# A change to a kernel

A Trainium2 kernel in raw Bass. Each change is traced through the code before it is run; then its result is given, and at the end why.

## The inputs

From the reference program:

~~~python
kernel_name = 'mk_audio_tower_d2_tok_audfeat256_r4_43ecfc'
~~~

The reference program's inputs, by name, type and shape:

~~~text
x: float32 [32, 750, 64]
L0_tok_score_proj: float32 [64, 1]
L0_attn_ln_gamma: float32 [64]
L0_attn_ln_beta: float32 [64]
L0_attn_Wq: float32 [64, 64]
L0_attn_bq: float32 [64]
L0_attn_Wk: float32 [64, 64]
L0_attn_bk: float32 [64]
L0_attn_Wv: float32 [64, 64]
L0_attn_bv: float32 [64]
L0_attn_Wpos: float32 [64, 64]
L0_attn_u_bias: float32 [4, 16]
L0_attn_v_bias: float32 [4, 16]
L0_attn_Wout: float32 [64, 64]
L0_attn_bout: float32 [64]
L0_ffn_gate_w: float32 [64, 8]
L0_ffn_gate_b: float32 [8]
L0_ffn_W1: float32 [8, 64, 128]
L0_ffn_b1: float32 [8, 128]
L0_ffn_W2: float32 [8, 128, 64]
L0_ffn_b2: float32 [8, 64]
L1_attn_x_r: float32 [8, 2048, 64]
L1_attn_y: float32 [8, 2048, 64]
L1_attn_W_in: float32 [64, 64]
L1_attn_b_in: float32 [64]
L1_attn_W_slice: float32 [8, 64]
L1_attn_b_slice: float32 [64]
L1_attn_temperature: float32 [1, 8, 1, 1]
L1_attn_W_q: float32 [8, 8]
L1_attn_b_q: float32 [8]
L1_attn_W_k: float32 [8, 8]
L1_attn_b_k: float32 [8]
L1_attn_W_v: float32 [8, 8]
L1_attn_b_v: float32 [8]
L1_attn_W_out: float32 [64, 64]
L1_attn_b_out: float32 [64]
L1_ffn_hl_w: float32 [4, 16, 64]
L1_ffn_hl_b: float32 [4, 16]
L1_ffn_wq: float32 [4, 4, 16, 16]
L1_ffn_wk: float32 [4, 16, 16]
L1_ffn_wv: float32 [4, 16, 16]
L1_ffn_gate_w: float32 [4, 4, 64]
L1_ffn_gate_b: float32 [4, 4]
L1_ffn_ln_g: float32 [16]
L1_ffn_ln_b: float32 [16]
L1_ffn_fc1_w: float32 [16, 16]
L1_ffn_fc1_b: float32 [16]
L1_ffn_fc2_w: float32 [16, 16]
L1_ffn_fc2_b: float32 [16]
L1_ffn_fnorm_g: float32 [16]
L1_ffn_fnorm_b: float32 [16]
L1_ffn_fgate_w: float32 [4, 64]
~~~

## The kernel

This version passes the check below. Parts that the changes do not touch are left out, as marked.

~~~python
from contextlib import ExitStack
import numpy as np
import concourse.bass as bass
from concourse import mybir
F32 = mybir.dt.float32
BF16 = mybir.dt.bfloat16
ALU = mybir.AluOpType
ACT = mybir.ActivationFunctionType
AX = mybir.AxisListType.X
NB = 32
N_IN = 750
S = N_IN // 2
D = 64
TP = 125
# ... lines 15 to 18 left out
HS, DS, G = 8, 8, 64
PS = HS // 2
DS1 = DS + 1
HE, EE, DH2 = 4, 4, 16
QE = HE * EE
# ... lines 24 to 28 left out
class Pack:
    def __init__(self):
        self.parts, self.at, self.width = [], {}, 0
# ... lines 32 to 72 left out
    last = np.zeros((TP, NT, H0))
# ... lines 74 to 118 left out
def weight_layout(w):
# ... lines 120 to 162 left out
    k.add("b2", np.tile(m["b2"], (3, 1)))
# ... lines 164 to 189 left out
    for n in range(HE):
        rows = slice(n * DH2, (n + 1) * DH2)
        for e in range(EE):
# ... lines 193 to 196 left out
    gw = z(128, EE, HE * EE)
    for n in range(HE):
        for e in range(EE):
            gw[32 * n:32 * n + DH2, e, n * EE:(n + 1) * EE] = l["gate_w"][n, :, e * DH2:(e + 1) * DH2].T
# ... lines 201 to 212 left out
class Tally:
    def __init__(self, sem):
        self.sem, self.base, self.n = sem, 0, 0
# ... lines 216 to 218 left out
    def wait(self, eng):
        eng.wait_ge(self.sem, self.base + self.n)
# ... lines 221 to 223 left out
def wait(eng, sem, value):
    if not isinstance(value, int) or value > 0:
        eng.wait_ge(sem, value)
# ... lines 227 to 245 left out
def alive(b, n):
    return not isinstance(b, int) or 0 <= b < n
class Core:
    def __init__(self, nc, ctx, packs, nb):
        self.nc, self.nb = nc, nb
        fpack, bpack, wpack = packs
        self.sb = lambda name, shape, dt=F32: ctx.enter_context(nc.sbuf_tensor(name, shape, dt))
        self.sem = lambda name: nc.alloc_semaphore(name=name)
        self.fc = self.sb("fconst", [128, fpack.width])
        self.bc = self.sb("bconst", [128, bpack.width], BF16)
        self.wc = self.sb("weights", [128, wpack.width])
        self.F = lambda name: fpack.view(self.fc, name)
        self.B = lambda name: bpack.view(self.bc, name)
        self.W = lambda name: wpack.view(self.wc, name)
        self.bank = ctx.enter_context(nc.psum_tensor("psum", [128, 8, 512], F32))
        self.h = self.sb("h_all", [TP, nb, NT * D])
        self.half = self.sb("minus_half", [TP, 4 * NT])
def score_tokens(k, x_dram, fpack_dram, bpack_dram, wpack_dram, s_dram, t):
    nc, nb = k.nc, k.nb
# ... lines 265 to 274 left out
    with ExitStack() as ctx:
        xs = ctx.enter_context(nc.sbuf_tensor("x_chunks", [TP, 2, chunk, D], F32))
        prod = ctx.enter_context(nc.sbuf_tensor("prod", [TP, chunk, D], F32))
        s_rows = ctx.enter_context(nc.sbuf_tensor("s_rows", [128, 2, TP], F32))
        block = ctx.enter_context(nc.Block())
# ... lines 280 to 295 left out
        def _(dve):
            own = Tally(dve_own)
            nc.vector.memset(k.half[:], -0.5).then_inc(half_set, 1)
            own.link(dve, nc.vector.memset(t.xT[:], 0.0))
            own.up(nc.vector.memset(t.xT[D:D + 2], 1.0))
            own.up(nc.vector.memset(t.xn[:, :, D:], 0.0))
            own.up(nc.vector.memset(t.ctx[:, :, D:], 0.0))
            own.up(nc.vector.memset(t.RW[:], 0.0))
            own.up(nc.vector.memset(t.maxT[:], 0.0))
# ... lines 305 to 356 left out
class SelectAttend:
    def __init__(self, k, ctx):
        nb = k.nb
        sb = lambda name, shape, dt=F32: ctx.enter_context(k.nc.sbuf_tensor(name, shape, dt))
        self.x = sb("x_tokens", [TP, 2, CI, D])
        self.score = sb("score", [TP, nb * CI])
        self.gate = sb("gate", [TP, nb * CI])
        self.s_row = sb("s_row", [TP, 2, N_IN])
        self.s_loc = sb("s_loc", [TP, CI])
        self.xg = sb("x_gated", [TP, CI, D])
        self.counted = sb("counted", [TP, N_IN], BF16)
        self.rank = sb("rank", [TP, CI])
        self.hot = sb("one_hot", [TP, CI, S])
        self.h_new = sb("h_new", [TP, NT * D])
        self.stats = sb("stats", [TP, NT, 6])
        self.mv = sb("mean_var", [TP, NT, 2])
        self.rstd = sb("rstd", [TP, NT])
        self.xn = sb("xn", [TP, NT, 128])
        self.xT = sb("xT", [96, 2, S + 1])
        self.RW = sb("RW", [96, 2, H0 * D])
        self.rot = sb("rot", [128, 4, S])
        self.Q = sb("Q", [128, 2 * H0, 2, S])
        self.K = sb("K", [128, 2, H0, S])
        self.q_tok = sb("q_tok", [TP, NT, D])
        self.v_aug = sb("v_aug", [TP, 2, NT, 128])
        self.v_next = sb("v_next", [TP, 2, NT, D])
        self.qk = sb("qk_next", [TP, NT, D])
        self.s_next = sb("s_next", [TP, NT, H0])
        self.mx = sb("mx", [TP, NT, H0])
        self.neg_max = sb("neg_max", [TP, NT, 96], BF16)
        self.maxT = sb("maxT", [96, 2, S], BF16)
        self.e_next = sb("e_next", [TP, 2, NT * H0])
        self.E = sb("E", [TP, 3, 2, 500])
        self.cT = sb("cT", [128, S])
        self.e_v = sb("e_v", [TP, NT * H0, DH])
        self.den = sb("den", [TP, NT, H0])
        self.ctx = sb("ctx", [TP, NT, 128])
        self.ctxT = sb("ctxT", [96, S])
    def Qb(self, par):
        return self.Q[:, par * H0:(par + 1) * H0]
def select_attend(k, t, x_dram, s_dram):
    nc, nb, F, B, W, bank = k.nc, k.nb, k.F, k.B, k.W, k.bank
    sem = lambda n: k.sem("a_" + n)
    row_loaded, x_loaded, ranked, hot_ready, gathered, h_copied = map(sem, ("row_loaded", "x_loaded", "ranked", "hot", "gathered", "h_copied"))
    var_ready, rstd_ready, xn_ready, x_turned, xT_ready = map(sem, ("var", "rstd", "xn", "x_turned", "xT"))
# ... lines 402 to 404 left out
    m_ready, m_free, e_ready, e_done, pv_done = map(sem, ("m_ready", "m_free", "e_ready", "e_done", "pv_done"))
    neg_ready, neg_turned, maxT_ready, snext_ready, enext_ready = map(sem, ("neg", "neg_turned", "maxT", "snext", "enext"))
    cT_ready, ctx_turned, tok_ready, ctx_ready, ctxT_turned, ctxT_ready, out_ready, out_added = map(
        sem, ("cT", "c_turned", "tok", "ctx", "ctx_turned", "ctxT", "out", "out_added"))
# ... lines 409 to 411 left out
    def k_unit(jt):
        return ((0, TP * jt, 0, TP * (NT - jt)), (1, 0, TP * (NT - jt), TP * (jt + 1)))
# ... lines 414 to 416 left out
    with nc.Block() as block:
# ... lines 418 to 432 left out
        def _(pe):
            def project(b, par):
                xT = t.xT[:, par, :]
# ... lines 436 to 443 left out
                x = xT[:, 0:S]
                full = lambda bk: bank[:, bk, 0:S]
                tile = lambda it: xT[:, it * TP:(it + 1) * TP]
                after = lambda it: xT[:, it * TP + 1:(it + 1) * TP + 1]
# ... lines 448 to 455 left out
            def scores_for_exp(b, par, n):
                jt, hp = pairs[n]
                if n == 0:
                    pe.wait_ge(maxT_ready, b + 1)
                wait(pe, e_done, b * 6 + n)
                for i in range(2):
                    h = 2 * hp + i
                    out = bank[0:TP, 4 + i, :]
                    key = t.K[0:rows(h), par, h, jt * TP:(jt + 1) * TP]
                    for part, q0, c0, cols in k_unit(jt):
                        nc.tensor.matmul(out[:, c0:c0 + cols], key, t.Qb(par)[0:rows(h), h, part, q0:q0 + cols],
                                         start=part == 0, stop=False, skip_group_check=True)
                        nc.tensor.matmul(out[:, c0:c0 + cols], B("pick_head")[:, h, :], t.maxT[:, par, q0:q0 + cols],
                                         start=False, stop=False, skip_group_check=True)
                    nc.tensor.matmul(out[:, 0:TP], B("ident_b")[0:TP, 0:TP], B("m_low_k"),
                                     start=False, stop=False, skip_group_check=True)
                    w = TP if jt == 0 else 2 * TP
                    last = nc.tensor.matmul(out[:, 4 * TP - w:4 * TP], B("ident_b")[0:TP, 0:TP],
                                            B("m_up_k")[:, 2 * TP - w:], start=False, stop=True, skip_group_check=True)
                last.then_inc(e_ready, 1)
            def scores_for_max(b, par, n):
                it, hp = pairs[n]
                if n == 0:
                    pe.wait_ge(Q_rows, (b + 1) * 2)
                    pe.wait_ge(pa_free, b * 5 + 5)
                wait(pe, m_free, b * 6 + n)
                for i in range(2):
                    h = 2 * hp + i
                    out = bank[0:TP, 6 + i, :]
                    for part, j0, c0, cols in q_unit(it):
                        nc.tensor.matmul(out[:, c0:c0 + cols], t.Qb(par)[0:rows(h), h, part, it * TP:(it + 1) * TP],
                                         t.K[0:rows(h), par, h, j0:j0 + cols],
                                         start=part == 0, stop=False, skip_group_check=True)
                    nc.tensor.matmul(out[:, it * TP:(it + 1) * TP], B("ident_b")[0:TP, 0:TP], B("m_low_q"),
                                     start=False, stop=False, skip_group_check=True)
                    w = TP if it == NT - 1 else 2 * TP
                    c0 = TP * (it + 1)
                    last = nc.tensor.matmul(out[:, c0:c0 + w], B("ident_b")[0:TP, 0:TP], B("m_up_q")[:, 0:w],
                                            start=False, stop=True, skip_group_check=True)
                last.then_inc(m_ready, 1)
            def weigh_values(b, par, n):
                jt, hp = pairs[n]
                pe.wait_ge(e_done, b * 6 + n + 1)
                if n == 0:
                    wait(pe, out_added, b)
                for part, q0, c0, cols in k_unit(jt):
                    for i in range(2):
                        h = 2 * hp + i
                        last = nc.tensor.matmul(bank[32 * h:32 * h + 32, 3, q0:q0 + cols],
                                                t.v_aug[:, par, jt, 32 * h:32 * h + 32],
                                                t.E[:, n % 3, i, c0:c0 + cols],
                                                start=(jt == 0 and part == 0), stop=(jt == NT - 1 and part == 1),
                                                skip_group_check=True)
                last.then_inc(pv_done, 1)
            def finish(b):
                pe.wait_ge(cT_ready, b + 1)
                for it in range(NT):
                    last = nc.tensor.transpose(bank[0:TP, 3, it * 128:(it + 1) * 128],
                                               t.cT[:, it * TP:(it + 1) * TP], F("ident"))
                last.then_inc(ctx_turned, 1)
                pe.wait_ge(ctx_ready, b + 1)
                for it in range(NT):
                    last = nc.tensor.transpose(bank[:, 3, it * TP:(it + 1) * TP], t.ctx[:, it, :],
# ... lines 519 to 525 left out
            def turn_max(b):
                pe.wait_ge(neg_ready, b + 1)
                wait(pe, pa_free, b * 5 + 5)
                for it in range(NT):
                    last = nc.tensor.matmul(bank[0:96, 2, it * TP:(it + 1) * TP], t.neg_max[:, it, :],
                                            B("ident_b")[0:TP, 0:TP], start=True, stop=True)
                last.then_inc(neg_turned, 1)
            def gather(b, par):
# ... lines 534 to 542 left out
                for it in range(NT):
                    last = nc.tensor.transpose(bank[:, 0, it * TP:(it + 1) * TP], t.xn[:, it, :],
                                               F("ident")[0:TP, 0:TP])
                last.then_inc(x_turned, 1)
            def step(r, par):
                b1, b2 = r - 1, r - 2
                if alive(b1, nb):
                    if not isinstance(b1, int) or b1 > 0:
                        pe.wait_ge(maxT_ready, b1)
                    project(b1, 1 - par)
                for n in range(6):
                    if alive(b2, nb):
                        scores_for_exp(b2, par, n)
                    if alive(b1, nb):
                        scores_for_max(b1, 1 - par, n)
                    if alive(b2, nb) and n:
                        weigh_values(b2, par, n - 1)
                if alive(b2, nb):
                    weigh_values(b2, par, 5)
                    finish(b2)
                if alive(b1, nb):
                    turn_max(b1)
# ... lines 565 to 568 left out
        def _(dve):
# ... lines 570 to 597 left out
            def negate_max(b):
                dve.wait_ge(m_free, b * 6 + 6)
                own.link(dve, nc.vector.tensor_tensor(t.mx[:], t.mx[:], t.s_next[:], ALU.max))
                wait(dve, neg_turned, b)
                nc.vector.tensor_scalar(t.neg_max[:, :, 0:H0], t.mx[:], -1.0, None, ALU.mult).then_inc(neg_ready, 1)
                dve.wait_ge(neg_ready, b + 1)
# ... lines 604 to 624 left out
            def finish(b, par):
# ... lines 626 to 638 left out
                for it in range(NT):
                    heads = slice(it * H0, (it + 1) * H0)
                    last = nc.vector.tensor_tensor(t.ctx[:, it, 0:D].rearrange("p (h d) -> p h d", h=H0), t.e_v[:, heads, :],
# ... lines 642 to 647 left out
            def receive(b):
# ... lines 649 to 661 left out
                for it in range(NT):
                    last = nc.vector.tensor_scalar(t.xn[:, it, 0:D], t.h_new[:, it * D:(it + 1) * D],
# ... lines 664 to 686 left out
        def _(act):
            def projections(b, par):
                n = b * 5
                wait(act, e_ready, (b - 1) * 6)
                for p in range(2):
                    dst = (t.K[:, par], t.Qb(par))
                    for i in range(2):
                        act.wait_ge(pa_ready, n + 2 * p + i + 1)
                        for h in (2 * p, 2 * p + 1):
                            at = D if h % 2 == 0 else 0
                            src = bank[at:at + 32, 2, 0:S]
                            if i == 0:
                                last = nc.scalar.copy(t.K[at:at + 32, par, h, :], src)
                            else:
                                last = nc.scalar.copy(t.Qb(par)[at:at + 32, h, :, :],
# ... lines 702 to 705 left out
                nc.scalar.copy(flat3(t.v_aug[:, par]), bank[0:TP, 2, 0:NT * 128]).then_inc(pa_free, 1)
            def exponentials(b, n):
                act.wait_ge(e_ready, b * 6 + n + 1)
                wait(act, pv_done, b * 6 + n - 2)
                nc.scalar.activation(t.E[:, n % 3], bank[0:TP, 4:6, 0:4 * TP], ACT.Exp,
                                     scale=float(D) ** -0.5).then_inc(e_done, 1)
            def finish(b):
                act.wait_ge(pv_done, b * 6 + 6)
                wait(act, ctx_turned, b)
                nc.scalar.copy(t.cT[:], bank[:, 3, 0:S]).then_inc(cT_ready, 1)
                act.wait_ge(ctxT_turned, b + 1)
                wait(act, out_ready, b)
                nc.scalar.copy(t.ctxT[0:D, :], bank[0:D, 3, 0:S]).then_inc(ctxT_ready, 1)
            def keep_max(b, par):
                act.wait_ge(neg_turned, b + 1)
                wait(act, e_ready, (b - 1) * 6)
                nc.scalar.copy(t.maxT[:, par, :], bank[0:96, 2, 0:S]).then_inc(maxT_ready, 1)
# ... lines 723 to 726 left out
            def receive(b, par):
                act.wait_ge(x_turned, b + 1)
                wait(act, pv_ready, (b - 1) * 6)
                nc.scalar.activation(t.xT[0:D, par, 0:S], bank[0:D, 0, 0:S], ACT.Identity, bias=W("beta"),
                                     scale=W("gamma")).then_inc(xT_ready, 1)
            def step(r, par):
# ... lines 733 to 735 left out
                if alive(b2, nb):
                    for n in range(6):
                        exponentials(b2, n)
# ... lines 739 to 745 left out
        def _(pool):
            own = Tally(own_pool)
            def rotations(b, par):
                wait(pool, e_ready, (b - 1) * 6)
# ... lines 750 to 763 left out
            def step(r, par):
                if alive(r - 1, nb):
                    rotations(r - 1, 1 - par)
                if alive(r, nb):
# ... lines 768 to 775 stand in the diff
        self.carry = sb("carry", [TP, 1])
        self.h, self.stats, self.mv = sb("h_loc", [TP, NT * D]), sb("stats", [TP, NT, 6]), sb("mean_var", [TP, NT, 2])
        self.rstd, self.xn, self.xT = sb("rstd", [TP, NT]), sb("xn", [TP, NT, 128]), sb("xT", [96, 2, S])
        self.copied, self.summed, self.var, self.root = sem("copied"), sem("summed"), sem("var"), sem("root")
        self.root_own, self.applied, self.turned, self.kept = sem("root_own"), sem("applied"), sem("turned"), sem("kept")
    def clear(self, dve, own):
        nc = self.k.nc
        own.link(dve, nc.vector.memset(self.xT[:], 0.0))
        own.up(nc.vector.memset(self.xT[D:D + 1], 1.0))
        own.up(nc.vector.memset(self.xn[:, :, D:], 0.0))
# ... lines 786 to 790 left out
        for it in range(NT):
# ... lines 792 to 795 left out
        for it in range(NT):
# ... lines 797 to 804 left out
    def apply(self, dve, b):
# ... lines 806 to 809 left out
        for it in range(NT):
            last = nc.vector.tensor_scalar(self.xn[:, it, 0:D], self.h[:, it * D:(it + 1) * D], self.mv[:, it, 0:1],
                                           self.rstd[:, it:it + 1], ALU.subtract, ALU.mult)
        last.then_inc(self.applied, 1)
    def turn(self, pe, b):
# ... lines 815 to 821 stand in the diff
        nc, k = self.k.nc, self.k
# ... lines 823 to 829 stand in the diff
        sb = lambda name, shape, dt=F32: ctx.enter_context(nc.sbuf_tensor("x_" + name, shape, dt))
        sem = lambda n: k.sem("x_" + n)
        norm = Norm(k, ctx, "xn_")
# ... lines 833 to 846 left out
        block = ctx.enter_context(nc.Block())
        @block.tensor
        def _(pe):
            pe.wait_ge(cleared, 1)
            def up(b, par, e):
                n = b * NE + e
                if e == 0:
                    pe.wait_ge(norm.kept, b + 1)
                    pe.wait_ge(cw_kept, b + 1)
                wait(pe, gelu_done, n - 1)
                nc.tensor.matmul(bank[:, 2 + e % 2, 0:S], W("w1")[:, e, :], norm.xT[:, par, :], start=True,
# ... lines 858 to 869 left out
            def gate(b, par):
                pe.wait_ge(norm.kept, b + 1)
                wait(pe, cw_kept, b)
                for it in range(NT):
                    last = nc.tensor.matmul(bank[0:TP, 1, it * NE:(it + 1) * NE], norm.xT[:, par, it * TP:(it + 1) * TP],
# ... lines 875 to 889 left out
                    last = nc.tensor.matmul(bank[0:TP, 7, it * D:(it + 1) * D], partsTf[:, par, cols], W("b2"),
                                            start=False, stop=True, skip_group_check=True)
# ... lines 892 to 910 left out
        def _(act):
# ... lines 912 to 916 left out
            def keep_weights(b, par):
                act.wait_ge(cw_turned, b + 1)
                wait(act, spread, (b - 1) * NE)
                nc.scalar.copy(partsT[0:3 * NE, par, :], bank[0:3 * NE, 1, 0:S])
                wait(act, out_ready, b - 1)
                nc.scalar.copy(partsTf[:, par, :], bank[0:3 * NE, 1, 0:S]).then_inc(cw_kept, 1)
            def step(r, par):
# ... lines 924 to 929 left out
                if alive(b, nb):
                    act.wait_ge(down, b * NE + NE)
                    wait(act, out_ready, b)
                    nc.scalar.copy(yT[:], bank[:, 6, 0:S]).then_inc(y_kept, 1)
# ... lines 934 to 1005 left out
def slices(k):
    nc, nb, F, B, W, bank = k.nc, k.nb, k.F, k.B, k.W, k.bank
    R = HS * DS1
    with ExitStack() as ctx:
        sb = lambda name, shape, dt=F32: ctx.enter_context(nc.sbuf_tensor("s_" + name, shape, dt))
        sem = lambda n: k.sem("s_" + n)
        norm = Norm(k, ctx, "sn_")
        WL, MB, rtemp = sb("WL", [96, HS * G]), sb("MB", [R, R]), sb("rtemp", [96, HS])
        top, neg, maxT = sb("top", [TP, NT * HS]), sb("neg", [TP, NT, 96], BF16), sb("maxT", [96, S], BF16)
        E, ET = sb("E", [TP, NT, HS * G]), sb("ET", [128, 2, PS, S])
# ... lines 1016 to 1022 left out
        t_ready, l_ready, topped, neg_ready, max_turned, max_kept = map(
# ... lines 1024 to 1033 left out
        block = ctx.enter_context(nc.Block())
        tile = lambda v, par, it: v[:, par, it * TP:(it + 1) * TP]
        @block.tensor
        def _(pe):
# ... lines 1038 to 1043 left out
            def logits(b, par):
                pe.wait_ge(norm.kept, b + 1)
                wait(pe, tok_ready, b)
                for it in range(NT):
                    last = nc.tensor.matmul(bank[0:TP, 1, it * D:(it + 1) * D], tile(norm.xT, par, it), W("w_in"),
# ... lines 1049 to 1051 left out
                for it in range(NT):
                    last = nc.tensor.matmul(bank[0:TP, 2 + it, :], tile(norm.xT, par, it), WL[:], start=True,
                                            stop=False, skip_group_check=True)
                    last.then_inc(l_ready, 1)
            def turn_max(b):
                pe.wait_ge(neg_ready, b + 1)
                wait(pe, eT_done, b * PS)
                for it in range(NT):
                    last = nc.tensor.matmul(bank[0:96, 6, it * TP:(it + 1) * TP], neg[:, it, :],
                                            B("ident_b")[0:TP, 0:TP], start=True, stop=True)
                last.then_inc(max_turned, 1)
            def less_max(b):
                pe.wait_ge(max_kept, b + 1)
                for it in range(NT):
                    last = nc.tensor.matmul(bank[0:TP, 2 + it, :], maxT[:, it * TP:(it + 1) * TP], B("pick_slices"),
                                            start=False, stop=True, skip_group_check=True)
                last.then_inc(lm_ready, 1)
            def turned_logits(b, par, p):
                wait(pe, eT_done, b * PS + p - 1)
                cols = slice(p * 128, (p + 1) * 128)
                nc.tensor.matmul(bank[:, 6 + p % 2, 0:S], WL[:, cols], norm.xT[:, par, 0:S], start=True, stop=False,
                                 skip_group_check=True)
                nc.tensor.matmul(bank[:, 6 + p % 2, 0:S], B("pick_slices")[:, cols], maxT[:], start=False, stop=True,
# ... lines 1075 to 1129 left out
            def step(r, par):
# ... lines 1131 to 1136 left out
                if one_:
                    turn_max(b1)
# ... lines 1139 to 1163 left out
        def _(act):
            def keep_max(b):
                act.wait_ge(max_turned, b + 1)
                wait(act, g_ready, b * PS)
                nc.scalar.copy(maxT[:], bank[0:96, 6, 0:S]).then_inc(max_kept, 1)
# ... lines 1169 to 1176 left out
            def keep_projected(b):
                act.wait_ge(kqv_ready, b + 1)
                wait(act, o_ready, b)
                nc.scalar.copy(kq[:], bank[0:R, 5, 0:128])
                nc.scalar.copy(vals[:], bank[:, 5, 128:128 + PS * DS]).then_inc(kq_kept, 1)
# ... lines 1182 to 1188 left out
            def step(r, par):
# ... lines 1190 to 1204 left out
                if two:
                    act.wait_ge(eA_turned, b2 + 1)
                    wait(act, o_ready, b2)
                    nc.scalar.copy(EAT[:], bank[:, 5, :]).then_inc(eAT_kept, 1)
                if alive(r, nb):
                    norm.keep(act, r, par, [(g_ready, (r - 1) * PS)])
                if two:
                    act.wait_ge(att_turned, b2 + 1)
                    wait(act, res_ready, b2)
                    nc.scalar.copy(attT[0:D, :], bank[0:D, 5, 0:S]).then_inc(attT_kept, 1)
            rounds(act, step, 2, own_x[1], nb)
        @block.vector
        def _(dve):
# ... lines 1218 to 1239 left out
            def maxima(b):
                for it in range(NT):
                    dve.wait_ge(l_ready, b * NT + it + 1)
                    wait(dve, neg_ready, b)
# ... lines 1244 to 1248 left out
                nc.vector.tensor_scalar(neg[:, :, 0:HS], top[:].rearrange("p (t h) -> p t h", t=NT), -1.0, None,
                                        ALU.mult).then_inc(neg_ready, 1)
# ... lines 1251 to 1347 left out
def first_heads(k, res):
    nc, W, bank = k.nc, k.W, k.bank
    with ExitStack() as ctx:
        norm = Norm(k, ctx, "f_")
        ready, read, own_dve = k.sem("f_ready"), k.sem("f_read"), k.sem("f_own_dve")
        block = ctx.enter_context(nc.Block())
# ... lines 1354 to 1367 left out
        def _(pe):
            for b in range(HE):
                norm.turn(pe, b)
                pe.wait_ge(norm.kept, b + 1)
                wait(pe, read, b)
                for it in range(NT):
                    last = nc.tensor.matmul(bank[0:TP, 1, it * DH2:(it + 1) * DH2],
                                            norm.xT[:, b % 2, it * TP:(it + 1) * TP],
# ... lines 1376 to 1380 left out
                norm.keep(act, b, b % 2, [(ready, b - 1)])
def query_experts(k, res, qk_dram, out):
# ... lines 1383 to 1388 stand in the diff
    RS = len(q_parts) * DH2
# ... lines 1390 to 1396 stand in the diff
        rest = sb("rest", [128, NP, S])
        Q, K = sb("Q", [RS, 3, QE, S], BF16), sb("K", [RS, 3, HE, S], BF16)
        v_aug, nz = sb("v_aug", [TP, 3, NT, 128]), sb("nz", [128, 3, S])
        top, neg, maxT = sb("top", [TP, NT, QE]), sb("neg", [TP, NT, 96], BF16), sb("maxT", [96, S], BF16)
        E, cT = sb("E", [TP, 4, 512]), sb("cT", [128, EE, S])
        FW = HE * VS + QE
        tok = sb("tok", [TP, NT * EE, FW])
        gsel = sb("gsel", [128, EE, FW])
        rs, gp, gl = sb("rs", [TP, NT * EE, HE]), sb("gp", [TP, NT * EE, QE]), sb("gl", [TP, NT, QE])
        gtop, gex, gsum = sb("gtop", [TP, NT * HE]), sb("gex", [TP, NT * HE, EE]), sb("gsum", [TP, NT * HE])
        wt, wc = sb("wt", [TP, NT, EE, HE]), sb("wc", [TP, NT * EE, D])
# ... lines 1408 to 1415 left out
        folded, set_up, p_ready, nz_ready, nz_done, v_kept = map(sem, ("folded", "set_up", "p", "nz", "nz_done", "v_kept"))
        hi_done, rest_ready, parts_done, parts_stored, stacked = map(sem, ("hi", "rest", "parts", "parts_stored", "stacked"))
        m_ready, m_read, neg_ready, neg_turned, maxT_kept = map(sem, ("m", "m_read", "neg", "neg_turned", "maxT"))
        e_ready, e_done, v_done, c_kept = map(sem, ("e", "e_done", "v_done", "c_kept"))
        sel_ready, sel_read, g_ready, gex_done, sq_ready, sq_done, vs_ready, root_done = map(
# ... lines 1421 to 1423 left out
        fo_ready, fo_turned, foT_kept, fl_ready, fs_ready, fex_done, h_ready, stored = map(
            sem, ("fo", "fo_turned", "foT", "fl", "fs", "fex", "h", "stored"))
# ... lines 1426 to 1432 stand in the diff
        def _(sp):
            rows_of = qk_dram.rearrange("(a d) p i s -> p d a i s", d=DH2)
            keys_of = qk_dram.rearrange("(h a d) p i s -> a p i d h s", a=2, d=DH2)
            def stack(b, par):
# ... lines 1437 to 1439 left out
                wait(sp, e_ready, (b - 2) * NU)
# ... lines 1441 to 1458 left out
        def _(pe):
# ... lines 1460 to 1463 left out
            pe.wait_ge(set_up, 1)
            def project(b, i):
# ... lines 1466 to 1473 stand in the diff
                    nc.tensor.matmul(bank[:, 1, 0:S], WH[:, i, :], x, start=True, stop=True).then_inc(p_ready, 1)
                elif i == NP:
# ... lines 1476 to 1486 left out
            def scores_for_max(b, par, n):
                e, u = divmod(n, UE)
                back, heads, cols = units[u]
                it = NT - 1 - back
                out = bank[0:TP, 6 + n % 2, :]
                wait(pe, m_read, b * NU + n - 1)
                for i, h in enumerate(heads):
                    nc.tensor.matmul(out[:, i * cols:(i + 1) * cols], Q[:, par, h * EE + e, it * TP:(it + 1) * TP],
                                     K[:, par, h, 0:cols], start=i == 0, stop=False, skip_group_check=True)
                mask(out, heads, cols, cols - TP, "m_low_q").then_inc(m_ready, 1)
            def scores_for_exp(b, par, n):
                e, u = divmod(n, UE)
                jt, heads, cols = units[u]
                out = bank[0:TP, 4 + n % 2, :]
                if n == 0:
                    pe.wait_ge(maxT_kept, b + 1)
                wait(pe, e_done, b * NU + n - 1)
                for i, h in enumerate(heads):
                    nc.tensor.matmul(out[:, i * cols:(i + 1) * cols], K[:, par, h, jt * TP:(jt + 1) * TP],
                                     Q[:, par, h * EE + e, jt * TP:S], start=i == 0, stop=False, skip_group_check=True)
                    nc.tensor.matmul(out[:, i * cols:(i + 1) * cols], B("pick_query")[:, h * EE + e, :], maxT[:, jt * TP:S],
                                     start=False, stop=False, skip_group_check=True)
                mask(out, heads, cols, 0, "m_low_k").then_inc(e_ready, 1)
            def weigh_values(b, par, n):
                e, u = divmod(n, UE)
# ... lines 1512 to 1526 stand in the diff
                last.then_inc(neg_turned, 1)
            def tail(b, n):
                if n < NT:
                    if n == 0:
                        pe.wait_ge(c_kept, (b + 1) * EE)
                        wait(pe, fs_ready, b)
                    wait(pe, sel_read, b * NT + n)
                    for e in range(EE):
# ... lines 1535 to 1560 stand in the diff
                                                W("fgate"), start=True, stop=True)
                    last.then_inc(fl_ready, 1)
            def step(r, par):
# ... lines 1564 to 1589 stand in the diff
            def first_part(b, i):
                act.wait_ge(p_ready, b * (NP + 1) + i + 1)
                if i == 0:
                    wait(act, parts_stored, b * 16)
                nc.scalar.copy(parts[:, 0, i, :], bank[:, 1, 0:S]).then_inc(hi_done, 1)
            def keep_values(b, par):
                act.wait_ge(p_ready, (b + 1) * (NP + 1))
                wait(act, v_done, (b - 2) * NU)
                nc.scalar.copy(flat3(v_aug[:, par]), bank[0:TP, 1, 0:NT * 128]).then_inc(v_kept, 1)
            def exponentials(b, n):
                jt, heads, cols = units[n % UE]
                act.wait_ge(e_ready, b * NU + n + 1)
                wait(act, v_done, b * NU + n - 3)
                used = slice(0, len(heads) * cols)
                nc.scalar.activation(E[:, n % 4, used], bank[0:TP, 4 + n % 2, used], ACT.Exp).then_inc(e_done, 1)
            def tail(b, n):
                if n < NT:
                    act.wait_ge(sel_ready, b * NT + n + 1)
                    if n == 0:
                        wait(act, sq_ready, 2 * b)
                    nc.scalar.copy(tok[:, n * EE:(n + 1) * EE, :],
                                   bank[0:TP, 3, 0:EE * FW].rearrange("p (e f) -> p e f", e=EE)).then_inc(sel_read, 1)
# ... lines 1612 to 1639 stand in the diff
                    if alive(r, nb):
                        if m == 2:
                            norm.keep(act, r, 0, [(nz_ready, r)])
                        if m in (4, 6, 8):
# ... lines 1644 to 1653 stand in the diff
            own = Tally(own_dve)
            norm.clear(dve, own)
            for v in (neg, fx, fo, zeros):
# ... lines 1657 to 1666 left out
            own.up(nc.vector.tensor_copy(gsel[:, :, 0:HE * VS], F("sel").rearrange("p (o d) -> p o d", o=1)
                                         .to_broadcast((128, EE, HE * VS))))
# ... lines 1669 to 1672 left out
            own.link(dve, nc.vector.memset(WH[D:D + 1, NP, :].rearrange("p (n d) -> p n d", n=HE)[:, :, DH2:VS], 1.0))
            nc.vector.memset(norm.carry[:], 0.0).then_inc(set_up, 1)
            def maxima(b, n):
# ... lines 1676 to 1681 stand in the diff
                nc.vector.tensor_reduce(dst, src, AX, ALU.max).then_inc(m_read, 1)
            def negate_max(b):
                dve.wait_ge(m_read, (b + 1) * NU)
                wait(dve, neg_turned, b)
                nc.vector.tensor_scalar(neg[:, :, 0:QE], top[:], -1.0, None, ALU.mult).then_inc(neg_ready, 1)
            def normalise_start(b, i):
                own.link(dve, nc.vector.tensor_reduce(mean[:], y[:], AX, ALU.add))
                nc.vector.scalar_tensor_tensor(y[:], mean[:].rearrange("p (a o) -> p a o", o=1)
                                               .to_broadcast((TP, NT * HE, DH2)), -1.0 / DH2, y[:],
                                               ALU.mult, ALU.add).then_inc(sq_ready, 1)
# ... lines 1692 to 1701 left out
            def tail(b, par, n):
                if n == 3:
# ... lines 1704 to 1706 left out
                    own.link(dve, nc.vector.tensor_tensor(
                        gp[:].rearrange("p a (h e) -> p a h e", h=HE),
                        tok[:, :, HE * VS:].rearrange("p a (h e) -> p a h e", h=HE),
                        rs[:].rearrange("p a (h o) -> p a h o", o=1).to_broadcast((TP, NT * EE, HE, EE)), ALU.mult))
# ... lines 1711 to 1714 left out
                    nc.vector.tensor_tensor(heads, heads, gtop[:].rearrange("p (a o) -> p a o", o=1)
                                            .to_broadcast((TP, NT * HE, EE)), ALU.subtract).then_inc(g_ready, 1)
                if n == 4:
# ... lines 1718 to 1720 left out
                    own.link(dve, nc.vector.tensor_tensor(gex[:], gex[:], gsum[:].rearrange("p (a o) -> p a o", o=1)
                                                          .to_broadcast((TP, NT * HE, EE)), ALU.mult))
                    own.link(dve, nc.vector.tensor_tensor(wt[:], gex[:].rearrange("p (t h) e -> p t e h", t=NT),
                                                          rs[:].rearrange("p (t e) h -> p t e h", t=NT), ALU.mult))
                    own.link(dve, nc.vector.tensor_tensor(
# ... lines 1726 to 1728 left out
                        .to_broadcast((TP, NT * EE, HE, DH2)), ALU.mult))
                    own.link(dve, nc.vector.tensor_reduce(by_tile(y[:]), wc[:].rearrange("p (t e) f -> p t f e", t=NT),
                                                          AX, ALU.add))
                    own.link(dve, nc.vector.tensor_tensor(by_tile(y[:]), by_tile(y[:]), res[:], ALU.add))
# ... lines 1733 to 1763 stand in the diff
                    own.link(dve, nc.vector.reciprocal(fs[:], fs[:]))
                    own.link(dve, nc.vector.tensor_tensor(l3, l3, fs[:].rearrange("p (t o) -> p t o", o=1)
# ... lines 1766 to 1778 left out
                                        ALU.subtract).then_inc(rest_ready, 1)
            def step(r, par):
# ... lines 1781 to 1790 stand in the diff
                        tail(b3, par, m)
# ... lines 1792 to 1800 stand in the diff
                if alive(b2, nb):
                    keep_context(b2, (par - 2) % 3, EE - 1)
                if alive(b1, nb):
                    negate_max(b1)
# ... lines 1805 to 1811 stand in the diff
            own = Tally(own_pool)
            def other_parts(b, i):
                pool.wait_ge(rest_ready, b * NP + i + 1)
                own.link(pool, nc.gpsimd.tensor_tensor(parts[:, 1, i, :], rest[:, i, :], zeros[:], ALU.add))
                nc.gpsimd.tensor_tensor(parts[:, 2, i, :], rest[:, i, :], parts[:, 1, i, :],
                                        ALU.subtract).then_inc(parts_done, 1)
            def step(r, par):
# ... lines 1819 to 1828 stand in the diff
                    take_root(b, 1)
            def take_root(b, i):
# ... lines 1831 to 1839 left out
def tower(nc, nb, x, fpack, bpack, wpack, packs, s_dram, qk_dram, out):
    with ExitStack() as ctx:
        k = Core(nc, ctx, packs, nb)
# ... lines 1843 to 1866 left out
    nb = x.shape[0]
# ... lines 1868 to 1873 left out
~~~

## The check

Each version is built for the chip and then run in the instruction-level simulator with its race detector on. The run must end, and the outputs must be finite and agree with the reference within bounds. A version can fail by a data race, a semaphore race, a deadlock, NaN or inf, wrong values, a read of memory that it has not written, or a refusal by the build. The simulator fills memory that was never written with NaN and refuses most reads of bytes that still belong to an earlier tile.

## Change 1, to the kernel above

~~~diff
--- before.py
+++ after.py
@@ -768,8 +768,9 @@
                     normalise(r)
             rounds(pool, step, 2, own, nb)
 class Norm:
-    def __init__(self, k, ctx, phase):
+    def __init__(self, k, ctx, phase, bank=0):
         nc = k.nc
+        self.bank = k.bank[:, bank]
         sb = lambda name, shape, dt=F32: ctx.enter_context(nc.sbuf_tensor(phase + name, shape, dt))
         sem = lambda n: k.sem(phase + n)
         self.k = k
@@ -815,7 +816,7 @@
         nc, k = self.k.nc, self.k
         pe.wait_ge(self.applied, b + 1)
         for it in range(NT):
-            last = nc.tensor.transpose(k.bank[:, 0, it * TP:(it + 1) * TP], self.xn[:, it, :],
+            last = nc.tensor.transpose(self.bank[:, it * TP:(it + 1) * TP], self.xn[:, it, :],
                                        k.F("ident")[0:TP, 0:TP])
         last.then_inc(self.turned, 1)
     def keep(self, act, b, par, users):
@@ -823,7 +824,7 @@
         act.wait_ge(self.turned, b + 1)
         for s, value in users:
             wait(act, s, value)
-        nc.scalar.copy(self.xT[0:D, par, :], k.bank[0:D, 0, 0:S]).then_inc(self.kept, 1)
+        nc.scalar.copy(self.xT[0:D, par, :], self.bank[0:D, 0:S]).then_inc(self.kept, 1)
 def experts(k):
     nc, nb, F, B, W, bank = k.nc, k.nb, k.F, k.B, k.W, k.bank
     with ExitStack() as ctx:
@@ -1383,6 +1384,7 @@
     nc, nb, F, B, W, bank = k.nc, k.nb, k.F, k.B, k.W, k.bank
     units = [(0, (h,), 3 * TP) for h in range(HE)] + [(1, (0, 1), 2 * TP), (1, (2, 3), 2 * TP), (2, (0, 1, 2, 3), TP)]
     UE = len(units)
+    LAG = 2
     NU = EE * UE
     NP = 3
     q_parts, k_parts = (0, 0, 1, 0, 1, 2), (0, 1, 0, 2, 1, 0)
@@ -1390,7 +1392,7 @@
     with ExitStack() as ctx:
         sb = lambda name, shape, dt=F32: ctx.enter_context(nc.sbuf_tensor("qe_" + name, shape, dt))
         sem = lambda n: k.sem("q_" + n)
-        norm = Norm(k, ctx, "qn_")
+        norm = Norm(k, ctx, "qn_", 1)
         WH = sb("WH", [96, NP + 1, 128])
         parts = sb("parts", [128, 3, NP, S], BF16)
         zeros = sb("zeros", [128, S])
@@ -1426,7 +1428,7 @@
         own_dve, own_pool = sem("own_dve"), sem("own_pool")
         own_x = [Tally(sem("own" + n)) for n in ("pe", "act", "sp")]
         block = ctx.enter_context(nc.Block())
-        steps = {i * NU // 16: i for i in range(16)}
+        steps = {i * NU // 20: i for i in range(20)}
         def step_behind(n):
             return steps.get(n)
         @block.sync
@@ -1466,8 +1468,6 @@
                 x = norm.xT[:, 0, :]
                 if i == 0:
                     pe.wait_ge(norm.kept, b + 1)
-                    wait(pe, nz_done, b)
-                    wait(pe, maxT_kept, b - 1)
                 elif i <= NP:
                     pe.wait_ge(rest_ready, b * NP + i)
                 if i < NP:
@@ -1512,15 +1512,15 @@
                 jt, heads, cols = units[u]
                 pe.wait_ge(e_done, b * NU + n + 1)
                 if u == 0:
-                    wait(pe, c_kept, b * EE + e)
+                    wait(pe, c_kept, b * EE + e - 1)
                 for i, h in enumerate(heads):
-                    last = nc.tensor.matmul(bank[32 * h:32 * h + 32, 2, jt * TP:S],
+                    last = nc.tensor.matmul(bank[32 * h:32 * h + 32, 2 - 2 * (e % 2), jt * TP:S],
                                             v_aug[:, par, jt, 32 * h:32 * h + 32], E[:, n % 4, i * cols:(i + 1) * cols],
                                             start=jt == 0, stop=jt == NT - 1, skip_group_check=True)
                 last.then_inc(v_done, 1)
-            def turn_max(b, projected):
+            def turn_max(b):
                 pe.wait_ge(neg_ready, b + 1)
-                pe.wait_ge(nz_done, projected)
+                pe.wait_ge(nz_done, min(b + 2, nb) if isinstance(b, int) else b + 2)
                 for it in range(NT):
                     last = nc.tensor.matmul(bank[0:96, 1, it * TP:(it + 1) * TP], neg[:, it, :],
                                             B("ident_b")[0:TP, 0:TP], start=True, stop=True)
@@ -1535,26 +1535,26 @@
                         last = nc.tensor.matmul(bank[0:TP, 3, e * FW:(e + 1) * FW], cT[:, e, n * TP:(n + 1) * TP],
                                                 gsel[:, e, :], start=True, stop=True)
                     last.then_inc(sel_ready, 1)
-                if n == 7:
+                if n == 8:
                     pe.wait_ge(fx_ready, b + 1)
                     for it in range(NT):
                         last = nc.tensor.transpose(bank[:, 3, it * TP:(it + 1) * TP], fx[:, it, :], F("ident")[0:TP, 0:TP])
                     last.then_inc(fx_turned, 1)
-                if n == 8:
+                if n == 9:
                     pe.wait_ge(fxT_kept, b + 1)
                     nc.tensor.matmul(bank[0:D, 3, 0:S], W("fc1"), fxT[:], start=True, stop=True).then_inc(h1_ready, 1)
-                if n == 9:
+                if n == 11:
                     pe.wait_ge(h1T_ready, b + 1)
                     for it in range(NT):
                         last = nc.tensor.matmul(bank[0:TP, 3, it * D:(it + 1) * D], h1T[:, it * TP:(it + 1) * TP],
                                                 W("fc2"), start=True, stop=True)
                     last.then_inc(h2_ready, 1)
-                if n == 12:
+                if n == 16:
                     pe.wait_ge(fo_ready, b + 1)
                     for it in range(NT):
                         last = nc.tensor.transpose(bank[:, 3, it * TP:(it + 1) * TP], fo[:, it, :], F("ident")[0:TP, 0:TP])
                     last.then_inc(fo_turned, 1)
-                if n == 13:
+                if n == 17:
                     pe.wait_ge(foT_kept, b + 1)
                     for it in range(NT):
                         last = nc.tensor.matmul(bank[0:TP, 3, it * HE:(it + 1) * HE], foT[:, it * TP:(it + 1) * TP],
@@ -1564,26 +1564,29 @@
                 b1, b2, b3 = r - 1, r - 2, r - 3
                 if alive(b1, nb):
                     pe.wait_ge(stacked, (b1 + 1) * 32 * len(q_parts))
-                for n in range(NU):
+                for n in range(NU + LAG):
+                    if alive(b1, nb) and n < NU:
+                        scores_for_max(b1, (par - 1) % 3, n)
                     if alive(b2, nb):
-                        scores_for_exp(b2, (par - 2) % 3, n)
-                    if alive(b1, nb):
-                        scores_for_max(b1, (par - 1) % 3, n)
-                    if alive(b2, nb) and n > 1:
-                        weigh_values(b2, (par - 2) % 3, n - 2)
+                        if n == 1:
+                            turn_max(b2)
+                        if n >= LAG:
+                            scores_for_exp(b2, (par - 2) % 3, n - LAG)
+                        if n >= LAG + 2:
+                            weigh_values(b2, (par - 2) % 3, n - LAG - 2)
                     m = step_behind(n)
                     if alive(b3, nb) and m is not None:
                         tail(b3, m)
                     if alive(r, nb):
                         if m == 2:
+                            wait(pe, nz_done, r)
+                            wait(pe, maxT_kept, r - 1)
                             norm.turn(pe, r)
                         if m in (4, 6, 8, 10, 12):
                             project(r, m // 2 - 2)
                 if alive(b2, nb):
                     weigh_values(b2, (par - 2) % 3, NU - 2)
                     weigh_values(b2, (par - 2) % 3, NU - 1)
-                if alive(b1, nb):
-                    turn_max(b1, r + 1 if alive(r, nb) else nb)
             rounds(pe, step, 3, own_x[0], nb, 3)
         @block.scalar
         def _(act):
@@ -1612,28 +1615,33 @@
                 if n == 3:
                     act.wait_ge(g_ready, b + 1)
                     nc.scalar.activation(flat3(gex[:]), flat3(gl[:]), ACT.Exp).then_inc(gex_done, 1)
-                if n in (4, 10):
-                    act.wait_ge(sq_ready, 2 * b + (n == 10) + 1)
+                if n in (4, 12):
+                    act.wait_ge(sq_ready, 2 * b + (n == 12) + 1)
                     nc.scalar.activation(sq[:], y[:], ACT.Square).then_inc(sq_done, 1)
-                if n == 7:
+                if n == 8:
                     act.wait_ge(fx_turned, b + 1)
                     wait(act, h1T_ready, b)
                     nc.scalar.copy(fxT[0:D, :], bank[0:D, 3, 0:S]).then_inc(fxT_kept, 1)
-                if n == 8:
+                if n == 9:
                     act.wait_ge(h1_ready, b + 1)
                     nc.scalar.activation(r1[:], bank[0:D, 3, 0:S], ACT.Relu).then_inc(r1_done, 1)
-                if n == 12:
+                if n == 16:
                     act.wait_ge(fo_turned, b + 1)
                     wait(act, fl_ready, b)
                     nc.scalar.copy(foT[:], bank[0:D, 3, 0:S]).then_inc(foT_kept, 1)
-                if n == 14:
+                if n == 18:
                     act.wait_ge(fs_ready, b + 1)
                     nc.scalar.activation(fl[:], fl[:], ACT.Exp).then_inc(fex_done, 1)
             def step(r, par):
                 b1, b2, b3 = r - 1, r - 2, r - 3
-                for n in range(NU):
+                for n in range(NU + LAG):
                     if alive(b2, nb):
-                        exponentials(b2, n)
+                        if n == 1:
+                            act.wait_ge(neg_turned, b2 + 1)
+                            wait(act, e_ready, b2 * NU)
+                            nc.scalar.copy(maxT[:], bank[0:96, 1, 0:S]).then_inc(maxT_kept, 1)
+                        if n >= LAG:
+                            exponentials(b2, n - LAG)
                     m = step_behind(n)
                     if alive(b3, nb) and m is not None:
                         tail(b3, m)
@@ -1644,10 +1652,6 @@
                             first_part(r, m // 2 - 2)
                         if m == 10:
                             keep_values(r, par)
-                if alive(b1, nb):
-                    act.wait_ge(neg_turned, b1 + 1)
-                    wait(act, e_ready, b1 * NU)
-                    nc.scalar.copy(maxT[:], bank[0:96, 1, 0:S]).then_inc(maxT_kept, 1)
             rounds(act, step, 3, own_x[1], nb, 3)
         @block.vector
         def _(dve):
@@ -1676,6 +1680,8 @@
                 e, u = divmod(n, UE)
                 back, heads, cols = units[u]
                 it = NT - 1 - back
+                if n == 0:
+                    wait(dve, neg_ready, b)
                 dve.wait_ge(m_ready, b * NU + n + 1)
                 src = bank[0:TP, 6 + n % 2, 0:len(heads) * cols].rearrange("p (i c) -> p i c", c=cols)
                 dst = top[:, it, :].rearrange("p (h e) -> p h e", h=HE)[:, heads[0]:heads[-1] + 1, e]
@@ -1733,31 +1739,31 @@
                     normalise_start(b, 0)
                 if n == 5:
                     normalise_sum(b, 0)
-                if n == 6:
+                if n == 7:
                     normalise_end(b, 0, fx[:, :, 0:D], fx_ready)
-                if n == 9:
+                if n == 10:
                     dve.wait_ge(r1_done, b + 1)
                     wait(dve, h2_ready, b)
                     nc.vector.scalar_tensor_tensor(h1T[0:D, :], fxT[0:D, :], 0.0, r1[:], ALU.not_equal,
                                                    ALU.mult).then_inc(h1T_ready, 1)
-                if n == 10:
+                if n == 12:
                     dve.wait_ge(h2_ready, b + 1)
                     h2 = bank[0:TP, 3, 0:NT * D].rearrange("p (t f) -> p t f", t=NT)
                     own.link(dve, nc.vector.scalar_tensor_tensor(by_tile(y[:]), fx[:, :, 0:D], 0.0, h2, ALU.not_equal, ALU.mult))
                     own.link(dve, nc.vector.tensor_tensor(by_tile(y[:]), by_tile(y[:]), fx[:, :, 0:D], ALU.add))
                     normalise_start(b, 1)
-                if n == 11:
+                if n == 13:
                     normalise_sum(b, 1)
-                if n == 12:
+                if n == 15:
                     normalise_end(b, 1, fo[:, :, 0:D], fo_ready)
-                if n == 14:
+                if n == 18:
                     dve.wait_ge(fl_ready, b + 1)
                     lg = bank[0:TP, 3, 0:NT * HE].rearrange("p (t h) -> p t h", t=NT)
                     own.link(dve, nc.vector.tensor_reduce(fs[:], lg, AX, ALU.max))
                     nc.vector.tensor_tensor(fl[:].rearrange("p (t h) -> p t h", t=NT), lg,
                                             fs[:].rearrange("p (t o) -> p t o", o=1).to_broadcast((TP, NT, HE)),
                                             ALU.subtract).then_inc(fs_ready, 1)
-                if n == 15:
+                if n == 19:
                     dve.wait_ge(fex_done, b + 1)
                     l3 = fl[:].rearrange("p (t h) -> p t h", t=NT)
                     own.link(dve, nc.vector.tensor_reduce(fs[:], l3, AX, ALU.add))
@@ -1781,10 +1787,10 @@
                 b1, b2, b3 = r - 1, r - 2, r - 3
                 if alive(r, nb):
                     norm.start(dve, r)
-                for n in range(NU):
-                    if alive(b1, nb):
+                for n in range(NU + LAG):
+                    if alive(b1, nb) and n < NU:
                         maxima(b1, n)
-                    if alive(b2, nb) and n % UE == 2 and n > UE:
+                    if alive(b2, nb) and n % UE == LAG + 2 and n > UE:
                         keep_context(b2, (par - 2) % 3, n // UE - 1)
                     m = step_behind(n)
                     if alive(b3, nb) and m is not None:
@@ -1792,9 +1798,9 @@
                     if alive(r, nb):
                         if m == 1:
                             norm.apply(dve, r)
-                        if m in (4, 6, 8):
+                        if m in (5, 7, 9):
                             leave_rest(r, m // 2 - 2)
-                        if m == 12:
+                        if m == 13:
                             dve.wait_ge(nz_ready, r + 1)
                             nc.vector.tensor_scalar(nz[:, par, :], bank[:, 1, 0:S], 0.0, None,
                                                     ALU.not_equal).then_inc(nz_done, 1)
@@ -1805,7 +1811,7 @@
             def keep_context(b, par, e):
                 dve.wait_ge(v_done, b * NU + UE * (e + 1))
                 wait(dve, sel_ready, b * NT)
-                nc.vector.tensor_tensor(cT[:, e, :], bank[:, 2, 0:S], nz[:, par, :], ALU.mult).then_inc(c_kept, 1)
+                nc.vector.tensor_tensor(cT[:, e, :], bank[:, 2 - 2 * (e % 2), 0:S], nz[:, par, :], ALU.mult).then_inc(c_kept, 1)
             rounds(dve, step, 3, own, nb, 3)
         @block.gpsimd
         def _(pool):
@@ -1819,10 +1825,10 @@
                 b = r - 3
                 if alive(r, nb):
                     norm.take_root(pool, r)
-                    other_parts(r, 0)
                 if alive(b, nb):
                     take_root(b, 0)
                 if alive(r, nb):
+                    other_parts(r, 0)
                     other_parts(r, 1)
                     other_parts(r, 2)
                 if alive(b, nb):
~~~

### Trace

1. The hunks in order.
 - `Norm` takes `bank=0` and stores `self.bank = k.bank[:, bank]`; `turn` and `keep` use it.
 - `query_experts` gains `LAG = 2`, and its Norm moves from bank 0 to bank 1.
 - `steps` becomes 20 slots over NU.
 - `project` loses its waits on `nz_done` and `maxT_kept`.
 - `weigh_values` alternates banks 2 and 0 by `e % 2`, and its wait becomes `c_kept >= b*EE+e-1`.
 - `turn_max` takes only `b`; the PE tail is renumbered 7,8,9,12,13 to 8,9,11,16,17.
 - The PE, ACT and DVE loops run `NU + LAG` trips. `turn_max` and the `maxT` copy move to trip 1 of the next round.
 - The ACT and DVE tails are renumbered; `maxima` gains a wait on `neg_ready`; `keep_context`, `leave_rest` and the nz step move.
 - The pool runs `take_root(b, 0)` before `other_parts(r, 0)`.

2. Numbers. `units` has 4+2+1 = 7 entries, so UE = 7, NU = 28, and n runs 0..29. `i * NU // 20` gives 0,1,2,4,5,7,8,9,11,12,14,15,16,18,19,21,22,23,25,26 for m = 0..19. Is any m lost by two keys colliding? All are distinct and below 30, so every tail step runs.

3. Norm's bank view. `k.bank[:, bank]` is a [128, 512] view, sliced again as `self.bank[:, it * TP:...]`. Slicing a view again is what `xT = t.xT[:, par, :]` followed by `xT[:, 0:S]` does. The other printed Norms keep bank 0. Transpose to PSUM and ACT from PSUM are legal.

4. Bank 1 now has turn_max, norm.turn and five projections. In round r, PE at n=1 runs `turn_max(b2)`, which waits for `nz_done >= min(b2+2, nb)`, that is r in the full rounds. nz of r-1 is the last read of bank 1 in round r-1, so those reads have ended. At n=2, m=2: `wait(pe, nz_done, r)`, `wait(pe, maxT_kept, r - 1)`. The copy for b2 = r-2 makes the count r-1, so norm.turn cannot overwrite an unread maximum. `project(r,0)` then waits for `norm.kept`, which ACT raises after reading bank 1.
 Drain: r = 33 has b2 = 31, min(33, 32) = 32, reachable. Is bank 1 free of the copy for b = 30 there? PE's `pe.wait_ge(maxT_kept, b + 1)` in `scores_for_exp(30, 0)` came in round 32. Closed. In the rounds r = 0 and 1 the waits are 0 or are met.

5. Banks 2 and 0. Index 0 (e=0) waits for c_kept 4b-1, that is e=2 of b-1, the last user of bank 2. Index 7 (e=1) waits for 4b, e=3 of b-1, the last user of bank 0. Index 14 waits for 4b+1, e=0; index 21 waits for 4b+2, e=1. Each is exactly the earlier reader of that bank. DVE reads `bank[:, 2 - 2 * (e % 2), 0:S]` with the same parity. All 128 partitions are written (four heads of 32) and jt=0 covers all S columns with `start` per quadrant, so nothing unwritten is read. Norm left bank 0, so no second owner is printed there.

6. keep_context trips: `n % UE == LAG + 2 and n > UE` gives 11, 18, 25 for e = 0, 1, 2, with e=3 after the loop. At n=11 it needs v_done 28b+7, index 6, issued by PE at n=10. At 18 it needs index 13 (PE n=17), at 25 index 20 (PE n=24). PE's wait at index 14 comes at n=18 and needs the keep of n=11. No cycle.
 weigh runs 0..25 in the loop at n=4..29, then 26 and 27: all 28, once each.

7. The maxima pipeline. `top` is rewritten by `maxima(b1, 0)` after `wait(dve, neg_ready, b)`: negate_max of b-1 has finished reading. `neg` is rewritten after `neg_turned >= b1`, which counts turn_max(r-2). `maxT` is rewritten after `e_ready >= b2*NU`, all readers of b2-1. ACT's copy at n=1 precedes `exponentials(b2, 0)` at n=2, and PE's `scores_for_exp(b2, 0)` at n=2 follows turn_max at n=1. Could ACT at n=1 be stuck behind PE? ACT at n=0 needs only sel_ready from PE n=0. Closed.

8. nz is read by DVE two rounds after DVE wrote it; the VectorE page of the Trainium skill warns that its drain does not make a same-engine read safe. PE's wait on `nz_done` in turn_max precedes weigh, whose `v_done` DVE waits for, so the order is carried. For the overwrite of the slot, PE's tail(b3, 0) waits for c_kept of r-3 before the nz projection that DVE awaits.

9. The tail chain, in trips: DVE m=3 (4), ACT exp m=3 (4), DVE m=4 (5), Square (5), sum m=5 (7), root on pool, end m=7 (9), PE transpose m=8 (11), ACT fxT m=8 (11), PE m=9 (12), ReLU m=9 (12), DVE h1T m=10 (14), PE m=11 (15), DVE m=12 (16), Square m=12 (16), sum m=13 (18), end m=15 (21), PE and ACT m=16 (22), PE m=17 (23), DVE then ACT m=18 (25), DVE m=19 (26). Each consumer is at or after its producer. Where they share a trip, could the producer's earlier instruction wait for the consumer's later one? At trip 25 DVE, after its maxima and before the tail, runs keep_context, which needs PE trip 24 and ACT exponential 20 (ACT trip 22). No. At trip 11 PE's weigh needs c_kept 4b, from an earlier round. No.
 Bank 3 is reopened by the next tail only after `fs_ready`, which follows both DVE reads of it.

10. Projections: PE m=4,6,8,10,12 (5,8,11,14,16); ACT first parts at 4,6,8; DVE `leave_rest` at m=5,7,9, index `m // 2 - 2` = 0,1,2. project(1) at trip 8 needs rest_ready from trip 7; project(2) at 11 from 9; project(3) at 14 from 12. keep_values is at trip 14 and nz on DVE at 18 after PE 16. The wait ahead of the nz projection lies in lines left out.

11. Pool order: `take_root(b, 0)` needs the sum of DVE trip 7, whose tail precedes `leave_rest(0)` in that trip. That sum depends on Square, not on other_parts. normalise_end(0) at trip 9 needs only this root. `take_root(b,1)` follows other_parts(2), fed at trip 12, before the sum of trip 18. No cycle is found. leave_rest's and SP's remaining waits are left out.

12. E has four slots: exponential k waits for v_done k-3, and weigh(k-4) is issued at PE trip k, before scores_for_exp(k) at trip k+2. Q, K and v_aug keep three slots; the waits `(b - 2) * NU` still name the last reader, scores_for_exp or weigh of b-3.

13. No fault is met in the printed lines. The riskiest new access is the norm transpose into bank 1 beside the turned maximum; `wait(pe, maxT_kept, r - 1)` closes it, with `wait(pe, c_kept, b * EE + e - 1)` next for the alternating banks. The forecast is a pass, with the remaining doubt in unseen waits.

Verdict before the run: it passes the check (chance of passing: 88 in 100).

### Result

The version passed the check.

## Why change 1 passed

A near version failed with a data race:

~~~text
RaceCondition: Single-core race (core 0)
WRITE(qe_top) without proper synchronization with prior op READ(qe_top) which is DVE instruction #6821, but this WRITE is only synchronized with DVE instructions through #6819.
Prior Instruction I-14855 : DVE TensorScalarPtr wait:S[q_neg_turned]>=R[DVE_tmp_13905] out=[dt.bfloat16@qe_neg_set:[[288, 125], [96, 3], [1, 16]]] in=[dt.float32@qe_top_set:[[48, 125], [1, 48]], -1] op0=AluOpType.mult reverse0=False op1=AluOpType.bypass reverse1=False apply_transpose=False is_tensor_scalar_addr=False is_scalar_tensor_tensor=False is_tensor_tensor_scan=False negate_second_output=False  update:S[q_neg]++1
[cut]
~~~

From that version to this one:

~~~diff
--- before.py
+++ after.py
@@ -1681,4 +1681,6 @@
                 back, heads, cols = units[u]
                 it = NT - 1 - back
+                if n == 0:
+                    wait(dve, neg_ready, b)
                 dve.wait_ge(m_ready, b * NU + n + 1)
                 src = bank[0:TP, 6 + n % 2, 0:len(heads) * cols].rearrange("p (i c) -> p i c", c=cols)
~~~

The place where the near version broke is `top` between two batches. At a round's end `negate_max(b1)` reads all of `top`; at trip 0 of the next round `maxima(b1, 0)` writes into it.

Before the change, PE ran `turn_max` after its loop. Its `pe.wait_ge(neg_ready, b + 1)` came ahead of the next round's `scores_for_max`, so `m_ready` carried the proof that `top` had been read.

Now PE issues `scores_for_max` for n = 0 and 1 before `turn_max(b2)` in trip 1. `m_ready` for those two no longer implies that `negate_max` has finished.

The line that restores the order is `wait(dve, neg_ready, b)` under `if n == 0:`; for b = b1 it demands that `negate_max(b1 - 1)` has completed. Later maxima follow that wait on the same queue.

The near version lacks only this wait. Its message names the prior READ of `qe_top` by the multiply by -1 that updates `q_neg`, and a WRITE ordered only through #6819 when #6821 is needed. The writer is likely the n = 0 reduction; the message as cut does not print it.

The rule is in the message, and the VectorE page of the Trainium skill likewise denies that queue order alone makes dependent Vector instructions safe. That page measured read-after-write; this write-after-read on a chip is not run.

The trace in hindsight. The forecast was right. Step 7 decided it: "`top` is rewritten by `maxima(b1, 0)` after `wait(dve, neg_ready, b)`". It did not say that moving `turn_max` removed the older protection, and step 13 ranked the bank 1 transpose and the alternating banks as riskier.

The 20 step slots, the keep trips 11, 18 and 25, and the `c_kept` counts 4b-1 to 4b+2 all recount.

Steps 10 and 11 left open the wait ahead of the nz projection and the remaining waits of `leave_rest` and SP; the pass settles these for the simulator only.

To carry over. When a PE step that waits on a Vector result moves behind the next batch's first matmuls, check which buffer reuse on Vector that wait was protecting through the matmuls' semaphore, and look for an explicit wait before the first overwrite.
